# A change to a kernel

A Trainium2 kernel in raw Bass. Each change is traced through the code before it is run; then its result is given, and at the end why.

## The inputs

The reference program's inputs, by name, type and shape:

~~~text
x: float32 [4096, 128]
adj: int32 [4096, 4096]
L0_gnn_W: float32 [128, 128]
L0_gnn_a: float32 [256, 1]
L0_ffn_ln1_w: float32 [128]
L0_ffn_ln2_w: float32 [128]
L0_ffn_wq: float32 [128, 128]
L0_ffn_wk: float32 [64, 128]
L0_ffn_wv: float32 [64, 128]
L0_ffn_wo: float32 [128, 128]
L0_ffn_router_w: float32 [8, 128]
L0_ffn_w1: float32 [8, 341, 128]
L0_ffn_w2: float32 [8, 128, 341]
L0_ffn_w3: float32 [8, 341, 128]
L1_gnn_W_w: float32 [128, 128]
L1_gnn_W_b: float32 [128]
L1_gnn_a: float32 [256, 1]
L1_ffn_router_w1: float32 [128, 64]
L1_ffn_router_b1: float32 [64]
L1_ffn_router_w2: float32 [64, 6]
L1_ffn_router_b2: float32 [6]
L1_ffn_expert_w1: float32 [6, 128, 128]
L1_ffn_expert_b1: float32 [6, 128]
L1_ffn_expert_w2: float32 [6, 128, 128]
L1_ffn_expert_b2: float32 [6, 128]
L1_ffn_expert_w3: float32 [6, 128, 128]
L1_ffn_expert_b3: float32 [6, 128]
L2_gnn_W: float32 [128, 128]
L2_gnn_b: float32 [128]
L2_gnn_a: float32 [128, 1]
L2_ffn_Wg: float32 [128, 8]
L2_ffn_bg: float32 [8]
L2_ffn_bias: float32 [8]
L2_ffn_W1: float32 [8, 128, 256]
L2_ffn_b1: float32 [8, 256]
L2_ffn_W2: float32 [8, 256, 128]
L2_ffn_b2: float32 [8, 128]
L3_gnn_W: float32 [128, 128]
L3_gnn_b_W: float32 [128]
L3_gnn_a_vec: float32 [256]
L3_gnn_b_a: float32 [1]
L3_ffn_Wg: float32 [128, 8]
L3_ffn_bg: float32 [8]
L3_ffn_W1: float32 [8, 128, 256]
L3_ffn_b1: float32 [8, 256]
L3_ffn_W2: float32 [8, 256, 128]
L3_ffn_b2: float32 [8, 128]
~~~

## The kernel

This version passes the check below. Parts that the changes do not touch are left out, as marked.

~~~python
from contextlib import ExitStack, contextmanager
import numpy as np
import concourse.bass as bass
from concourse import mybir
ALU = mybir.AluOpType
ACT = mybir.ActivationFunctionType
AX = mybir.AxisListType
F32 = mybir.dt.float32
BF16 = mybir.dt.bfloat16
U8 = mybir.dt.uint8
I32 = mybir.dt.int32
RMAX = bass.bass_isa.ReduceOp.max
P = 128
N = 4096
D = 128
T = N // P
G = 4
NG = T // G
GW = G * P
IC = 1024
NI = N // IC
NB = IC // P
# ... lines 23 to 28 stand in the diff
    def __init__(self, tensor, width):
        self.tensor, self.width, self.used = tensor, width, 0
    def cut(self, shape, dt=F32, align=1):
        size = {F32: 4, I32: 4, BF16: 2, U8: 1}[dt]
        n = int(np.prod(shape[1:]))
        columns = -(-n * size // 4)
        start = -(-self.used // align) * align
        assert start + columns <= self.width, (shape, start, self.width)
        self.used = start + columns
        flat = self.tensor[0:shape[0], start:start + columns]
        if dt != F32:
            flat = flat.bitcast(dt)[:, 0:n]
        names = [f"d{i}" for i in range(len(shape) - 1)]
        if len(names) > 1:
            flat = flat.rearrange(f"p ({' '.join(names)}) -> p {' '.join(names)}", **dict(zip(names, shape[1:])))
        return flat
@contextmanager
def stage(k):
    marks, before = (k.work.used, k.banks.used), k.nc.snapshot_sems()
    yield
    k.work.used, k.banks.used = marks
# ... lines 50 to 56 left out
def is_later(count):
    return not isinstance(count, int) or count > 0
# ... lines 59 to 62 left out
class LayerNorm:
    def __init__(self, k, name):
        self.k = k
        self.mean2, self.diff, self.m2, self.std = (k.work.cut([P, T]) for _ in range(4))
        self.step_done, self.var_ready, self.std_ready = (
            k.nc.alloc_semaphore(f"{name}_ln_{n}") for n in ("step_done", "var_ready", "std_ready"))
    def vector_part(self, dve):
# ... lines 70 to 73 left out
        nc.vector.tensor_tensor(diff[:], even_mean, odd_mean, ALU.subtract).then_inc(step_done, 1)
        dve.wait_ge(step_done, 1)
        nc.vector.scalar_tensor_tensor(out=diff[:], in0=diff[:], scalar=0.25, in1=diff[:],
                                       op0=ALU.mult, op1=ALU.mult).then_inc(step_done, 1)
        dve.wait_ge(step_done, 2)
        nc.vector.scalar_tensor_tensor(out=k.var[:], in0=m2[:], scalar=1.0 / D, in1=diff[:],
                                       op0=ALU.mult, op1=ALU.add).then_inc(step_done, 1)
# ... lines 81 to 85 left out
        nc.vector.scalar_tensor_tensor(out=k.shift[:], in0=mean2[:], scalar=-0.5, in1=k.rstd[:],
                                       op0=ALU.mult, op1=ALU.mult).then_inc(step_done, 1)
# ... lines 88 to 91 left out
def gnn_layer(k, name, kind, load_adj=False):
    nc, d = k.nc, k.dram
    with stage(k), ExitStack() as ctx:
        sb = lambda shape, dt=F32: k.work.cut(shape, dt)
        t = {
            "V": sb([P, T, VW]),
            "a_row": sb([P, N]) if kind != "tanh" else None,
# ... lines 99 to 104 stand in the diff
def gnn_project(k, name, kind, t):
    nc, x = k.nc, k.x
    V, a_row, b_col, b_exp = t["V"], t["a_row"], t["b_col"], t["b_exp"]
    tanh = kind == "tanh"
    bias = k.dram.get(f"{name}_b_row")
    with stage(k), ExitStack() as ctx:
# ... lines 111 to 117 stand in the diff
        b_row, b_wide, bc = sb([P, D]), sb([P, P]), sb([P, 1])
        ba = sb([P, 1])
        aw_row = sb([P, D])
        const2 = sb([P, 2])
        xn = [sb([P, G, D]) for u in range(2)]
        xT = [sb([P, GW]) for u in range(2)]
# ... lines 124 to 135 stand in the diff
        v_done, v_taken, a_taken = sem("v_done"), sem("v_taken"), sem("a_taken")
        h_ready, h_tanh, h_summed, h_scaled, h_taken = (
# ... lines 138 to 148 stand in the diff
            loads += [(WT[:], dr[f"{name}_WT"]), (a2[:], dr[f"{name}_a2"])]
        if bias is not None:
            loads += [(b_row[:], bias.partition_broadcast(P))]
            if not tanh:
                loads += [(bc[:], dr[f"{name}_b_col"])]
        has_ba = f"{name}_ba" in dr
        if has_ba:
            loads += [(ba[:], dr[f"{name}_ba"].partition_broadcast(P))]
        @block.sync
        def _(sp):
            for out, src in loads:
                sp.dma_start(out, src).then_inc(weights_in, 16)
        @block.gpsimd
        def _(pool):
            nc.gpsimd.memset(V[:, :, D:VW], 1.0).then_inc(ones_set, 1)
            pool.wait_ge(top_ready, 1)
            nc.gpsimd.partition_all_reduce(b_all[:], b_top[:], P, RMAX).then_inc(top_all, 1)
        @block.tensor
        def _(pe):
            def transposes(g, u):
                pe.wait_ge(xn_ready, g + 1)
                if is_later(g - 1):
                    pe.wait_ge(xT_ready, g - 1)
                for j in range(G):
                    last = nc.tensor.transpose(xT_ps[u][:, j * P:(j + 1) * P], xn[u][:, j, :], k.ident[:])
                last.then_inc(tr_done, 1)
            def project(g, u):
                pe.wait_ge(xT_ready, g + 1)
# ... lines 177 to 190 stand in the diff
            pe.wait_ge(weights_in, 16 * len(loads))
            if not tanh:
                nc.tensor.matmul(wa_ps, WT[:], a2[:], start=True, stop=True).then_inc(wa_done, 1)
                if bias is not None:
                    pe.wait_ge(wide_ready, 1)
                    nc.tensor.matmul(c_ps, b_wide[:], a2[:], start=True, stop=True).then_inc(wa_done, 1)
                pe.wait_ge(wa_ready, 1)
# ... lines 198 to 201 left out
                project(u, u)
            with pe.Fori(1, NG // 2 - 1) as i:
                for u in range(2):
                    transposes(i * 2 + (2 + u), u)
                for u in range(2):
                    project(i * 2 + u, u)
            for u in range(2):
                project(NG - 2 + u, u)
            if not tanh:
                pe.wait_ge(vsum_ready, 1)
                nc.tensor.matmul(sum_ps, k.ones[:], v_sum[:], start=True, stop=True).then_inc(sum_done, 1)
        @block.scalar
        def _(act):
            def copy_T(g, u):
                act.wait_ge(tr_done, g + 1)
                if is_later(g - 1):
                    act.wait_ge(v_done, g - 1)
                nc.scalar.activation(xT[u][:], xT_ps[u][:], ACT.Copy).then_inc(xT_ready, 1)
            def take(g, u):
                if tanh:
                    act.wait_ge(h_ready, g + 1)
# ... lines 223 to 229 stand in the diff
                copy_T(u, u)
            for u in range(2):
                copy_T(2 + u, u)
            if not tanh:
                act.wait_ge(const_ready, 1)
            for u in range(2):
                take(u, u)
            with act.Fori(1, NG // 2 - 1) as i:
                for u in range(2):
                    copy_T(i * 2 + (2 + u), u)
                for u in range(2):
                    take(i * 2 + u, u)
# ... lines 242 to 248 stand in the diff
            def link(ins):
                links[0] += 1
                ins.then_inc(chain, 1)
                dve.wait_ge(chain, links[0])
            def normalise(g, u):
                if is_later(g - 1):
                    dve.wait_ge(tr_done, g - 1)
                for j in range(G):
                    at = bass.ds(g * G + j, 1)
                    last = nc.vector.tensor_scalar(xn[u][:, j:j + 1, :], x[:, at, :], k.rstd[:, at], k.shift[:, at],
                                                   ALU.mult, ALU.add)
                last.then_inc(xn_ready, 1)
            def take(g, u):
                dve.wait_ge(v_done, g + 1)
                at = bass.ds(g * G, G)
# ... lines 264 to 277 stand in the diff
                nc.vector.tensor_reduce(h_sum[:, at], h[u][:], AX.X, ALU.add).then_inc(h_summed, 1)
                dve.wait_ge(h_summed, g + 1)
                nc.vector.tensor_tensor(h[u][:], h[u][:], aw_row[:, None, :].to_broadcast([P, G, D]),
                                        ALU.mult).then_inc(h_scaled, 1)
                dve.wait_ge(h_scaled, g + 1)
                nc.vector.tensor_reduce(b_col[:, at], h[u][:], AX.X, ALU.add).then_inc(h_taken, 1)
# ... lines 284 to 295 stand in the diff
                        link(nc.vector.tensor_copy(const2[:], c_ps))
                        nc.vector.tensor_tensor(const2[:, 0:1], const2[:, 0:1], ba[:], ALU.add).then_inc(const_ready, 1)
                    else:
                        nc.vector.tensor_copy(const2[:], c_ps).then_inc(const_ready, 1)
                else:
                    nc.vector.memset(const2[:], 0.0).then_inc(const_ready, 1)
            for u in range(2):
# ... lines 303 to 305 left out
            if tanh:
                for u in range(2):
                    reduce_h(u, u)
            with dve.Fori(1, NG // 2 - 1) as i:
# ... lines 310 to 313 left out
                if tanh:
                    for u in range(2):
                        reduce_h(i * 2 + u, u)
            for u in range(2):
                take(NG - 2 + u, u)
            if tanh:
                for u in range(2):
# ... lines 321 to 349 stand in the diff
    tanh, elu = kind == "tanh", kind == "elu"
    STEPS = 4
    RING = 4
# ... lines 353 to 365 stand in the diff
        mask_ready, act_passed = sem("mask_ready"), sem("act_passed")
        block = ctx.enter_context(nc.Block())
        if load_adj:
            @block.sync
            def _(sp):
                def load(s, jt, ic, u):
                    if is_later(s - (RING - 1)):
                        sp.wait_ge(mask_ready, s - (RING - 1))
                    sp.dma_start(adj[u][:], k.dram["adjT"][bass.ds(jt * P, P), bass.ds(ic * IC, IC)]).then_inc(adj_in[u], 16)
                for u in range(RING):
                    load(u, u, 0, u)
                with sp.Fori(1, T // RING) as i:
                    for u in range(RING):
                        load(i * RING + u, i * RING + u, 0, u)
                with sp.Fori(1, NI) as ic:
                    with sp.Fori(0, T // RING) as i:
                        for u in range(RING):
                            load(ic * T + i * RING + u, i * RING + u, ic, u)
        @block.scalar
        def _(act):
            def exps(ic, i, u):
# ... lines 387 to 399 stand in the diff
                    nc.scalar.activation(low[:], low[:], ACT.Exp).then_inc(low_exp, 1)
            if tanh:
                take(0)
                with act.Fori(1, NI) as ic:
                    take(ic)
            else:
                for u in range(STEPS):
                    exps(0, 0, u)
                with act.Fori(1, T // STEPS) as i:
                    for u in range(STEPS):
                        exps(0, i, u)
                with act.Fori(1, NI) as ic:
# ... lines 412 to 421 left out
                    with act.Fori(2, T // STEPS) as i:
# ... lines 423 to 427 left out
        def _(dve):
            def weights(ic, i, u):
                cols = bass.ds(ic * IC, IC)
                if load_adj:
                    for v in (u, u + 1):
                        dve.wait_ge(adj_in[v], (ic * (T // RING) + i) * 16 + 16)
                        nc.vector.tensor_scalar(mask[:, bass.ds(i * STEPS + v, 1), cols], adj[v][:, None, :], 0.0, None,
                                                ALU.is_gt).then_inc(mask_ready, 1)
                for v in (u, u + 1):
                    s, at = ic * T + i * STEPS + v, bass.ds(i * STEPS + v, 1)
                    if load_adj:
                        dve.wait_ge(mask_ready, s + 1)
                    if is_later(s - 1):
                        dve.wait_ge(p_used, s - 1)
                    if tanh:
                        nc.vector.tensor_copy(p[v % 2][:, None, :], mask[:, at, cols]).then_inc(p_ready, 1)
                    else:
                        dve.wait_ge(e_ready, s + 1)
                        nc.vector.scalar_tensor_tensor(out=p[v % 2][:, None, :], in0=e[v % 2][:, None, :],
                                                       scalar=b_exp[:, at], in1=mask[:, at, cols],
                                                       op0=ALU.max, op1=ALU.mult).then_inc(p_ready, 1)
            def link(n, ins):
# ... lines 450 to 457 stand in the diff
                    link(links + 1, nc.vector.tensor_scalar(lone[:], num[:, :, D], 0.0, None, ALU.is_equal))
                    link(links + 2, nc.vector.scalar_tensor_tensor(out=den[:], in0=lone[:], scalar=float(N), in1=num[:, :, D],
                                                                   op0=ALU.mult, op1=ALU.add))
                    for b in range(NB):
                        nc.vector.scalar_tensor_tensor(out=num[:, b, 0:D], in0=all_sum[:], scalar=lone[:, b:b + 1],
                                                       in1=num[:, b, 0:D], op0=ALU.mult, op1=ALU.add)
                    link(links + 3, nc.vector.reciprocal(inv[:], den[:]))
            def finish_quotients(ic, links):
                before = links + (2 if tanh else 3)
                link(before + 1, nc.vector.tensor_tensor(num[:, :, 0:D], num[:, :, 0:D],
                                                         inv[:, :, None].to_broadcast([P, NB, D]), ALU.mult))
                if elu:
                    nc.vector.tensor_scalar(low[:], num[:, :, 0:D], 0.0, None, ALU.min).then_inc(low_ready, 1)
                    link(before + 2, nc.vector.tensor_scalar(num[:, :, 0:D], num[:, :, 0:D], 0.0, -1.0, ALU.max, ALU.add))
            def finish_x(ic, links):
                tiles = bass.ds(ic * NB, NB)
                if elu:
                    dve.wait_ge(low_exp, ic + 1)
                    link(links + 6, nc.vector.tensor_tensor(num[:, :, 0:D], num[:, :, 0:D], low[:], ALU.add))
                nc.vector.tensor_tensor(x[:, tiles, :], x[:, tiles, :], num[:, :, 0:D], ALU.add).then_inc(x_added, 1)
                dve.wait_ge(x_added, ic + 1)
                for b in range(NB):
                    tile_stats(k, bass.ds(ic * NB + b, 1))
            n_links = 3 if tanh else 6 if elu else 4
            for u in range(0, STEPS, 2):
                weights(0, 0, u)
            with dve.Fori(1, T // STEPS) as i:
                for u in range(0, STEPS, 2):
                    weights(0, i, u)
            with dve.Fori(1, NI) as ic:
# ... lines 488 to 495 left out
                with dve.Fori(2, T // STEPS) as i:
                    for u in range(0, STEPS, 2):
                        weights(ic, i, u)
            last = NI - 1, (NI - 1) * n_links
            finish_denominators(*last)
            finish_quotients(*last)
            finish_x(*last)
        @block.tensor
        def _(pe):
# ... lines 505 to 518 stand in the diff
                    step(ic, i, 0)
                    step(ic, i, 1)
                step(ic, T // 2 - 1, 0)
                step(ic, T // 2 - 1, 1, last=True)
            chunk(0)
            with pe.Fori(1, NI) as ic:
                chunk(ic)
def ffn_spec(s):
    return {
        0: dict(E=8, hidden=[128, 128, 85], kind="gated", router="softmax_norm"),
        1: dict(E=6, hidden=[128], kind="deep", router="softmax_twice"),
        2: dict(E=8, hidden=[128, 128], kind="relu", router="softmax"),
        3: dict(E=8, hidden=[128, 128], kind="gelu", router="mask"),
    }[s]
def ffn_layer(k, s):
    nc, name, spec = k.nc, f"L{s}f", ffn_spec(s)
    with stage(k), ExitStack() as ctx:
        sb = lambda shape, dt=F32: k.work.cut(shape, dt)
        t = {"xT": sb([P, N]), "logits": sb([P, T, spec["E"]]),
# ... lines 538 to 541 left out
def ffn_transpose(k, name, spec, t, src=None):
    nc, x, E = k.nc, k.x if src is None else src, spec["E"]
    deep, gated = spec["kind"] == "deep", spec["kind"] == "gated"
    RH = D // 2
    with stage(k), ExitStack() as ctx:
        sb = lambda shape, dt=F32: k.work.cut(shape, dt)
        sem = lambda n: nc.alloc_semaphore(f"{name}_t_{n}")
        ps = lambda shape: k.banks.cut(shape, align=512)
# ... lines 550 to 557 left out
        xT_ps = [ps([P, GW]) for u in range(2)]
        rh_ps = [ps([RH, GW]) for u in range(2)] if deep else None
        lg_ps = ps([P, 512])
# ... lines 561 to 565 left out
        dr = k.dram
        loads = [(r_w[:], dr[f"{name}_r_w"])]
        loads += [(ln2[:], dr[f"{name}_ln2"])] if gated else [(r_b[:], dr[f"{name}_r_b"].partition_broadcast(P))]
        if deep:
            loads += [(r_w1[:], dr[f"{name}_r_w1"]), (r_b1[:], dr[f"{name}_r_b1"])]
# ... lines 571 to 577 left out
        def _(dve):
# ... lines 579 to 586 left out
            def keep(g, u):
                dve.wait_ge(xs_ready, g + 1)
                nc.vector.tensor_copy(t["xT"][:, bass.ds(g * GW, GW)], xs[u][:]).then_inc(xT_ready, 1)
# ... lines 590 to 601 left out
            dve.wait_ge(weights_in, 16 * len(loads))
# ... lines 603 to 611 left out
        def _(act):
            def copy_T(g, u):
# ... lines 614 to 617 left out
                nc.scalar.activation(xs[u][:], xT_ps[u][:], ACT.Copy, scale=ln2[:] if gated else 1.0).then_inc(xs_ready, 1)
# ... lines 619 to 625 left out
            act.wait_ge(weights_in, 16 * len(loads))
# ... lines 627 to 643 left out
        def _(pe):
# ... lines 645 to 672 left out
            pe.wait_ge(weights_in, 16 * len(loads))
# ... lines 674 to 683 left out
def ffn_route(k, name, spec, t):
    nc, E, router = k.nc, spec["E"], spec["router"]
    logits, gates = t["logits"], t["gates"]
    with stage(k), ExitStack() as ctx:
        sb = lambda shape, dt=F32: k.work.cut(shape, dt)
        sem = lambda n: nc.alloc_semaphore(f"{name}_r_{n}")
        first = sb([P, E])
# ... lines 691 to 700 left out
        def _(act):
            if softmax:
                act.wait_ge(to_exp, 1)
                nc.scalar.activation(score[:], score[:], ACT.Exp).then_inc(exp_done, 1)
            if router in ("softmax", "softmax_twice"):
                act.wait_ge(to_exp, 2 if softmax else 1)
                nc.scalar.activation(two[:], two[:], ACT.Exp).then_inc(exp_done, 1)
        @block.vector
        def _(dve):
            links = [0]
            def link(ins):
                links[0] += 1
                ins.then_inc(chain, 1)
                dve.wait_ge(chain, links[0])
# ... lines 715 to 720 left out
            if softmax:
                reduce(top[0][:], logits[:], ALU.max)
                nc.vector.tensor_tensor(score[:], logits[:], wide(top[0]), ALU.subtract).then_inc(to_exp, 1)
# ... lines 724 to 746 left out
            elif router != "mask":
                nc.vector.tensor_tensor(two[:], top[1][:], top[0][:], ALU.subtract).then_inc(to_exp, 1)
# ... lines 749 to 756 left out
def ffn_experts(k, name, spec, t):
    nc, x, E, kind, hidden = k.nc, k.x, spec["E"], spec["kind"], spec["hidden"]
    xT, gates = t["xT"], t["gates"]
# ... lines 760 to 766 left out
    with stage(k), ExitStack() as ctx:
        sb = lambda shape, dt=F32: k.work.cut(shape, dt)
        sem = lambda n: nc.alloc_semaphore(f"{name}_e_{n}")
        ps = lambda shape: k.banks.cut(shape, align=512)
# ... lines 771 to 787 left out
        dr = k.dram
        loads = [(w_in[:], dr[f"{name}_w_in"]), (w_out[:], dr[f"{name}_w_out"])]
# ... lines 790 to 800 left out
        def _(pe):
            def first_product(c, n):
                e, m = units[n]
                lo, w = sum(hidden[:m]), hidden[m]
# ... lines 805 to 839 left out
            pe.wait_ge(weights_in, 16 * len(loads))
# ... lines 841 to 851 left out
        def _(act):
# ... lines 853 to 875 left out
            act.wait_ge(weights_in, 16 * len(loads))
# ... lines 877 to 891 left out
        def _(dve):
            def product(c, n):
# ... lines 894 to 897 left out
                nc.vector.tensor_tensor(hid[u][0:w, :], act_out[n % 2][0:w, :], up_ps[u][0:w, :], ALU.mult).then_inc(hid_ready, 1)
            n_chain = 2 if bias else 1
            def add(c, e):
                done = (c * E + e) * n_chain
                dve.wait_ge(out_done, (c * E + e) * M + M + HS)
                for b in range(G):
                    at = bass.ds(c * G + b, 1)
                    ins = nc.vector.scalar_tensor_tensor(out=x[:, at, :], in0=y_ps[e % 2][:, b:b + 1, :], scalar=gates[:, at, e:e + 1],
# ... lines 906 to 908 left out
                if bias:
                    for b in range(G):
                        at = bass.ds(c * G + b, 1)
                        ins = nc.vector.scalar_tensor_tensor(out=x[:, at, :], in0=b_out[:, e:e + 1, :], scalar=gates[:, at, e:e + 1],
# ... lines 913 to 920 left out
            dve.wait_ge(weights_in, 16 * len(loads))
            with dve.Fori(0, NG) as c:
# ... lines 923 to 932 left out
                for b in range(G):
                    tile_stats(k, bass.ds(c * G + b, 1))
def ffn0_layer(k):
    nc, name, spec = k.nc, "L0f", ffn_spec(0)
    with stage(k), ExitStack() as ctx:
        sb = lambda shape, dt=F32: k.work.cut(shape, dt)
        dram_r = nc.dram_tensor("r_scratch", (N, D), F32, kind="Internal").ap()
        causal_attention(k, dram_r)
        t = {"xT": sb([P, N]), "logits": sb([P, T, spec["E"]]),
# ... lines 942 to 948 left out
def rms_norm_scale(k, r, dram_r):
    nc = k.nc
    with stage(k), ExitStack() as ctx:
        sem = lambda n: nc.alloc_semaphore(f"rms_{n}")
        square = [k.work.cut([P, G, D]) for u in range(2)]
# ... lines 954 to 971 left out
        def _(dve):
            nc.vector.memset(k.shift[:], 0.0)
            for g in range(NG):
                dve.wait_ge(squared, g + 1)
                nc.vector.tensor_reduce(k.rstd[:, g * G:(g + 1) * G], square[g % 2][:], AX.X, ALU.add).then_inc(reduced, 1)
            dve.wait_ge(reduced, NG)
            nc.vector.tensor_scalar(k.rstd[:], k.rstd[:], 1.0 / D, 1e-6, ALU.mult, ALU.add).then_inc(sum_ready, 1)
            dve.wait_ge(root_ready, 1)
# ... lines 980 to 986 stand in the diff
                "v": k.work.cut([P, T, NKV, HV])}
        q_parts = k.nc.dram_tensor("q_parts", (PARTS, P, N), BF16, kind="Internal").ap()
        k_parts = k.nc.dram_tensor("k_parts", (PARTS, NKV * HD, N), BF16, kind="Internal").ap()
        attention_project(k, kept, q_parts, k_parts)
        attention_attend(k, kept, q_parts, dram_r)
def attention_project(k, kept, q_parts, k_parts):
    nc, x, d, ka, kb, v = k.nc, k.x, k.dram, kept["ka"], kept["kb"], kept["v"]
    scale = 1.0 / float(np.sqrt(np.float32(HD)))
    with stage(k), ExitStack() as ctx:
        sb = lambda shape, dt=F32: k.work.cut(shape, dt)
        sem = lambda n: nc.alloc_semaphore(f"ap_{n}")
        ps = lambda shape: k.banks.cut(shape, align=512)
# ... lines 999 to 1008 left out
        parts = [sb([P, PARTS, GW], BF16), sb([KW, PARTS, GW], BF16)]
        xT_ps = [ps([P, GW]) for u in range(2)]
        ln = LayerNorm(k, "ap")
        f_ps = [ps([P, 2, GW]), ps([P, 2, GW])]
        v_ps = [ps([P, GW]) for u in range(2)]
        weights_in = sem("weights_in")
        tables_in = [sem(f"tables_in{u}") for u in range(2)]
        scaled, rms_ready, ones_set, chain = sem("scaled"), sem("rms_ready"), sem("ones_set"), sem("chain")
        xn_ready, tr_done, xs_ready = sem("xn_ready"), sem("tr_done"), sem("xs_ready")
        f_done, v_done, v_taken = sem("f_done"), sem("v_done"), sem("v_taken")
        rotated, high_ready, rest_ready, mid_ready, parts_ready = (
            sem(n) for n in ("rotated", "high_ready", "rest_ready", "mid_ready", "parts_ready"))
        parts_out, parts_in = [sem("q_out"), sem("k_out")], sem("parts_in")
        block = ctx.enter_context(nc.Block())
        loads = [(w_q[:], d["at_w_q"]), (w_qr[:], d["at_w_qr"]), (w_k[:], d["at_w_k"]), (w_kr[:], d["at_w_kr"]),
                 (w_v[:], d["at_w_v"]), (ln1[:], d["at_ln1"])]
        def tables(sp, c):
            cols = slice(c * GW, (c + 1) * GW)
# ... lines 1027 to 1031 left out
        def _(sp):
            for out, src in loads:
# ... lines 1034 to 1036 left out
            for c in range(NG):
                cols = slice(c * GW, (c + 1) * GW)
# ... lines 1039 to 1059 left out
        def _(pe):
            pe.wait_ge(weights_in, 16 * len(loads))
            for c in range(NG + 1):
# ... lines 1063 to 1069 left out
                if c:
                    last, xT = c - 1, xs[(c - 1) % 2]
                    pe.wait_ge(xs_ready, c)
                    for n, (w, width) in enumerate((((w_q, w_qr), P), ((w_k, w_kr), KW))):
# ... lines 1074 to 1076 left out
                        nc.tensor.matmul(f_ps[n][0:width, 1, :], w[1][:], xT[:], start=True, stop=True).then_inc(f_done, 1)
                    if last >= 2:
                        pe.wait_ge(v_taken, last - 1)
# ... lines 1080 to 1084 left out
        def _(act):
# ... lines 1086 to 1088 left out
            act.wait_ge(weights_in, 16 * len(loads))
            for c in range(NG + 1):
                if c < NG:
# ... lines 1092 to 1094 left out
                    nc.scalar.activation(xs[c % 2][:], xT_ps[c % 2][:], ACT.Copy, scale=ln1[:]).then_inc(xs_ready, 1)
                if c:
                    last = c - 1
                    for n in range(2):
# ... lines 1099 to 1101 left out
                        nc.scalar.activation(parts[n][:, 0, :], full[n][:], ACT.Copy).then_inc(high_ready, 1)
                    for n in range(2):
                        act.wait_ge(rest_ready, 2 * last + n + 1)
                        nc.scalar.activation(parts[n][:, 1, :], rest[n][:], ACT.Copy).then_inc(mid_ready, 1)
        @block.vector
        def _(dve):
            links = [0]
            def link(ins):
                links[0] += 1
                ins.then_inc(chain, 1)
                dve.wait_ge(chain, links[0])
# ... lines 1113 to 1121 left out
            for c in range(NG + 1):
# ... lines 1123 to 1130 left out
                if c:
# ... lines 1132 to 1135 left out
                    for n, (w, mul) in enumerate(((P, scale), (KW, 1.0))):
# ... lines 1137 to 1139 left out
                        nc.vector.scalar_tensor_tensor(out=rest[n][:], in0=f_ps[n][0:w, 1, :], scalar=mul,
                                                       in1=sin[last % 2][0:w, :], op0=ALU.mult, op1=ALU.mult).then_inc(rotated, 1)
                        dve.wait_ge(rotated, 4 * last + 2 * n + 1)
                        nc.vector.tensor_tensor(full[n][:], full[n][:], rest[n][:], ALU.add).then_inc(rotated, 1)
                    for n in range(2):
                        dve.wait_ge(high_ready, 2 * last + n + 1)
                        dve.wait_ge(rotated, 4 * last + 2 * n + 2)
                        nc.vector.tensor_tensor(rest[n][:], full[n][:], parts[n][:, 0, :], ALU.subtract).then_inc(rest_ready, 1)
                    dve.wait_ge(v_done, last + 1)
                    nc.vector.tensor_copy(v[:, last * G:(last + 1) * G, :, 0:HD],
                                          v_ps[last % 2][:, 0:G * KW].rearrange("p (t h e) -> p t h e", t=G, e=HD)).then_inc(v_taken, 1)
                    for n in range(2):
                        dve.wait_ge(rest_ready, 2 * last + n + 1)
                        dve.wait_ge(mid_ready, 2 * last + n + 1)
                        nc.vector.tensor_tensor(parts[n][:, 2, :], rest[n][:], parts[n][:, 1, :], ALU.subtract).then_inc(parts_ready, 1)
def attention_attend(k, kept, q_parts, dram_r):
    nc, x, d, ka, kb, v = k.nc, k.x, k.dram, kept["ka"], kept["kb"], kept["v"]
    with stage(k), ExitStack() as ctx:
        sb = lambda shape, dt=F32: k.work.cut(shape, dt)
        sem = lambda n: nc.alloc_semaphore(f"at_{n}")
        ps = lambda shape: k.banks.cut(shape, align=512)
        SCANS, UNITS = G * NH, G * NKV
# ... lines 1162 to 1174 left out
        s_ps = [ps([P, 2, GW]) for u in range(2)]
        acc = ps([P, NKV, GW])
# ... lines 1177 to 1182 left out
        s_done, p_ready, p_used, chain = sem("s_done"), sem("p_ready"), sem("p_used"), sem("chain")
# ... lines 1184 to 1188 left out
        loads = [(w_o[:], d["at_w_o"]), (tri[:], d["at_tri"]), (triT[:], d["at_triT"])]
# ... lines 1190 to 1221 left out
        def _(pool):
            nc.gpsimd.memset(zeros, 0.0).then_inc(constants_ready, 1)
            def copy_values(c, sc):
                for j in range(G):
                    at = units_before(c) + sc * UNITS + j * NKV
                    if is_later(at - UNITS + NKV):
                        pool.wait_ge(p_used, at - UNITS + NKV)
                    nc.gpsimd.tensor_copy(v_now[:, j, :, :], v[:, bass.ds(sc * G + j, 1), :, :]).then_inc(v_copied, 1)
# ... lines 1230 to 1235 left out
        def _(pe):
            def scan(c, sc, n, diagonal=False):
                b, head = n // NH, n % NH
                at, width = scans_before(c) + sc * SCANS + n, (b + 1) * P if diagonal else GW
# ... lines 1240 to 1247 left out
            def scores(c, sc, n, diagonal=False):
                j, kv = n // NKV, n % NKV
                at, lo = units_before(c) + sc * UNITS + n, j * P if diagonal else 0
# ... lines 1251 to 1259 left out
            def values(c, sc, n, diagonal=False):
# ... lines 1261 to 1264 left out
                lo = j * P if diagonal else 0
                for h in range(2):
                    ins = nc.tensor.matmul(acc[64 * h:64 * h + HV, kv, lo:GW], v_now[:, j, kv, :],
                                           p[kv][:, h, lo:GW], start=False, stop=diagonal and j == G - 1,
                                           skip_group_check=True)
                ins.then_inc(p_used, 1)
# ... lines 1271 to 1284 left out
            nc.tensor.transpose(s_ps[0][0:G * NH, 1, 0:P], top[:], k.ident[:]).then_inc(top_done, 1)
            for c in range(NG):
                if c:
                    pe.wait_ge(sums_copied, NKV * c)
                for kv in range(NKV):
                    nc.tensor.matmul(acc[:, kv, :], zeros, constants[:].rearrange("p n t -> p (n t)"), start=True, stop=False,
                                     skip_group_check=True)
# ... lines 1292 to 1316 left out
                if c + 1 < NG:
                    pe.wait_ge(top_ready, c + 2)
                    nc.tensor.transpose(s_ps[0][0:G * NH, 1, 0:P], top[:], k.ident[:]).then_inc(top_done, 1)
# ... lines 1320 to 1325 left out
        def _(act):
            def exps(c, sc, n, diagonal=False):
                j, kv = n // NKV, n % NKV
                at, lo = units_before(c) + sc * UNITS + n, j * P if diagonal else 0
                act.wait_ge(s_done, at + 1)
                if is_later(at - 1):
                    act.wait_ge(p_used, at - 1)
                nc.scalar.activation(p[kv][:, :, lo:GW], s_ps[kv][:, :, lo:GW], ACT.Exp).then_inc(p_ready, 1)
            def copy_top(c):
# ... lines 1335 to 1337 left out
                nc.scalar.activation(top_row[:], s_ps[0][0:G * NH, 1, 0:P], ACT.Copy, scale=-1.0).then_inc(top_copied, 1)
            act.wait_ge(weights_in, 16 * len(loads))
            nc.scalar.activation(ident16, k.ident[:], ACT.Copy).then_inc(constants_ready, 1)
            nc.scalar.activation(tri16, tri[:], ACT.Copy).then_inc(constants_ready, 1)
            nc.scalar.activation(triT16, triT[:], ACT.Copy).then_inc(constants_ready, 1)
            copy_top(0)
            for c in range(NG):
# ... lines 1345 to 1350 left out
                act.wait_ge(p_used, units_before(c + 1))
                for kv in range(NKV):
                    nc.scalar.activation(sums[kv][:], acc[:, kv, :], ACT.Copy).then_inc(sums_copied, 1)
                act.wait_ge(y_tr_done, c + 1)
                nc.scalar.activation(yT[:], s_ps[0][:, 0, :], ACT.Copy).then_inc(yT_ready, 1)
# ... lines 1356 to 1358 left out
        def _(dve):
            links = [0]
            def link(ins):
                links[0] += 1
                ins.then_inc(chain, 1)
                dve.wait_ge(chain, links[0])
            def greatest(c, sc, n, diagonal=False):
                b, head = n // NH, n % NH
                dve.wait_ge(scan_done, scans_before(c) + sc * SCANS + n + 1)
                nc.vector.tensor_reduce(tops[:, b, head, bass.ds(sc, 1)], scan_ps[n % 2][:, 0:(b + 1) * P if diagonal else GW],
                                        AX.X, ALU.max).then_inc(scan_taken, 1)
            def greatest_of_all(c):
# ... lines 1371 to 1373 left out
                nc.vector.tensor_reduce(top[:].rearrange("p (h b) -> p b h", h=NH), tops[:], AX.X, ALU.max).then_inc(top_ready, 1)
# ... lines 1375 to 1379 left out
            for c in range(NG):
# ... lines 1381 to 1388 left out
                for n in range(SCANS):
                    if n == 2:
# ... lines 1391 to 1394 left out
                        for kv in range(NKV):
                            for h in range(2):
                                ins = nc.vector.tensor_tensor(y[:, :, kv * 2 + h, :], sums_q[kv][:, h, :, 0:HD],
# ... lines 1398 to 1416 left out
def load_all(k):
    nc, parts = k.nc, 4
    with stage(k), ExitStack() as ctx:
# ... lines 1420 to 1422 left out
        tiles = T // parts
# ... lines 1424 to 1448 left out
def program(nc, dram, out, first=0, last=8):
    with ExitStack() as ctx:
        k = Kernel(nc, dram)
        k.out = out
        sb = lambda n, shape, dt=F32: ctx.enter_context(nc.sbuf_tensor(n, shape, dt))
# ... lines 1454 to 1459 left out
        k.banks = Workspace(ctx.enter_context(nc.psum_tensor("banks", [P, BANKS * 512], F32)), BANKS * 512)
# ... lines 1461 to 1471 left out
def lay_out(w):
    c = np.ascontiguousarray
    a = {"x": w["x"], "adjT": c(w["adj"].T), "ident": np.eye(P, dtype=np.float32)}
    for n, W, vec in ((0, w["L0_gnn_W"], w["L0_gnn_a"]), (1, w["L1_gnn_W_w"], w["L1_gnn_a"]),
                      (3, w["L3_gnn_W"].T, w["L3_gnn_a_vec"])):
# ... lines 1477 to 1486 left out
    def outward(W):
        e, h, d = W.shape
        tiles = -(-h // P)
# ... lines 1490 to 1498 left out
    for n, W in (("q", w["L0_ffn_wq"]), ("k", w["L0_ffn_wk"])):
# ... lines 1500 to 1522 left out
def kernel(**inputs):
# ... lines 1524 to 1527 left out
    for name, a in lay_out({n: np.asarray(v) for n, v in inputs.items()}).items():
        arrays[f"in_{name}_dram"] = a
        dram[name] = nc.dram_tensor(f"in_{name}_dram", a.shape, mybir.dt.from_np(a.dtype), kind="ExternalInput").ap()
# ... lines 1531 to 1533 left out
~~~

## The check

Each version is built for the chip and then run in the instruction-level simulator with its race detector on. The run must end, and the outputs must be finite and agree with the reference within bounds. A version can fail by a data race, a semaphore race, a deadlock, NaN or inf, wrong values, a read of memory that it has not written, or a refusal by the build. The simulator fills memory that was never written with NaN and refuses most reads of bytes that still belong to an earlier tile.

## Change 1, to the kernel above

~~~diff
--- before.py
+++ after.py
@@ -23,6 +23,7 @@
 VW = D + 1
 ROW_MAX = 70.0
 EPS = 1e-5
+PARTS = 3
 WORK = 19638
 BANKS = 8
 class Workspace:
@@ -99,6 +100,7 @@
             "b_col": sb([P, T]),
             "b_exp": sb([P, T]),
             "all_sum": sb([P, D]),
+            "V_parts": sb([P, T, PARTS, VW], BF16) if kind == "tanh" else None,
         }
         gnn_project(k, name, kind, t)
         gnn_attend(k, name, kind, t, load_adj)
@@ -111,7 +113,8 @@
         sb = lambda shape, dt=F32: k.work.cut(shape, dt)
         sem = lambda n: nc.alloc_semaphore(f"{name}_{n}")
         ps = lambda shape: k.banks.cut(shape, align=512)
-        W, WT = sb([P, D]), sb([P, D])
+        W_b, WT = sb([P, VW]), sb([P, D])
+        W = W_b[:, 0:D]
         a2 = sb([P, 2])
         wa = sb([P, 2])
         wa_wide = sb([P, P])
@@ -124,12 +127,13 @@
         h = [sb([P, G, D]) for u in range(2)] if tanh else None
         h_sum = sb([P, T]) if tanh else None
         b_top, b_all = sb([P, 1]), sb([P, 1])
-        v_sum = sb([P, D])
+        v_sum, v_part = sb([P, D]), sb([P, NG, D])
+        limit = sb([P, 1])
         xT_ps = [ps([P, GW]) for u in range(2)]
-        v_ps = [ps([P, G, D]) for u in range(2)]
-        a_ps = [ps([P, GW]) for u in range(2)]
+        v_ps = [ps([P, G, 256]) for u in range(2)]
+        a_ps = ps([P, GW])
         s_ps = ps([P, 512])
-        b_ps, wa_ps, c_ps, sum_ps = s_ps[:, 0:T], s_ps[:, 64:66], s_ps[:, 68:70], s_ps[:, 128:128 + D]
+        wa_ps, c_ps, sum_ps = s_ps[:, 64:66], s_ps[:, 68:70], s_ps[:, 128:128 + D]
         weights_in, ones_set = sem("weights_in"), sem("ones_set")
         wa_done, wa_ready, const_ready, wide_ready = (sem(n) for n in ("wa_done", "wa_ready", "const_ready", "wide_ready"))
         xn_ready, tr_done, xT_ready = sem("xn_ready"), sem("tr_done"), sem("xT_ready")
@@ -138,11 +142,15 @@
             sem(n) for n in ("h_ready", "h_tanh", "h_summed", "h_scaled", "h_taken"))
         chain, top_ready, top_all, shifted, exp_ready = (
             sem(n) for n in ("chain", "top_ready", "top_all", "shifted", "exp_ready"))
+        b_taken, v_summed = sem("b_taken"), sem("v_summed")
+        weight_ready, high_ready, v_scaled, rest_ready, mid_ready = (
+            sem(n) for n in ("weight_ready", "high_ready", "v_scaled", "rest_ready", "mid_ready"))
+        V_parts, SPLITS = t["V_parts"], 4
         vsum_ready, sum_done = sem("vsum_ready"), sem("sum_done")
         block = ctx.enter_context(nc.Block())
         ln = LayerNorm(k, name)
         dr = k.dram
-        loads = [(W[:], dr[f"{name}_W"])]
+        loads = [(W, dr[f"{name}_W"])]
         if tanh:
             loads += [(aw_row[:], dr[f"{name}_a_row"].partition_broadcast(P))]
         else:
@@ -177,14 +185,15 @@
                 if is_later(g - 1):
                     pe.wait_ge(v_taken, g - 1)
                     if not tanh:
-                        pe.wait_ge(a_taken, g - 1)
+                        pe.wait_ge(b_taken, g - 1)
+                width = D if tanh else VW
                 for j in range(G):
-                    block_T = xT[u][:, j * P:(j + 1) * P]
-                    last = nc.tensor.matmul(v_ps[u][:, j, :], block_T, W[:], start=True, stop=True)
-                    if not tanh:
-                        nc.tensor.matmul(b_ps[:, bass.ds(g * G + j, 1)], block_T, wa[:, 1:2], start=True, stop=True)
+                    last = nc.tensor.matmul(v_ps[u][:, j, 0:width], xT[u][:, j * P:(j + 1) * P], W_b[:, 0:width],
+                                            start=True, stop=True)
                 if not tanh:
-                    last = nc.tensor.matmul(a_ps[u][:], wa_wide[:], xT[u][:], start=True, stop=True)
+                    if is_later(g):
+                        pe.wait_ge(a_taken, g)
+                    last = nc.tensor.matmul(a_ps[:], wa_wide[:], xT[u][:], start=True, stop=True)
                 last.then_inc(v_done, 1)
             for u in range(2):
                 transposes(u, u)
@@ -223,7 +232,7 @@
                     nc.scalar.activation(h[u][:], h[u][:], ACT.Tanh).then_inc(h_tanh, 1)
                 else:
                     act.wait_ge(v_done, g + 1)
-                    nc.scalar.activation(a_row[:, bass.ds(g * GW, GW)], a_ps[u][:], ACT.Identity,
+                    nc.scalar.activation(a_row[:, bass.ds(g * GW, GW)], a_ps[:], ACT.Identity,
                                          bias=const2[:, 0:1]).then_inc(a_taken, 1)
             ln.scalar_part(act)
             for u in range(2):
@@ -242,7 +251,20 @@
             for u in range(2):
                 take(NG - 2 + u, u)
             act.wait_ge(shifted, 1)
-            nc.scalar.activation(b_exp[:], b_col[:], ACT.Exp, scale=1.0 if tanh else 0.2).then_inc(exp_ready, 1)
+            nc.scalar.activation(b_exp[:], b_exp[:], ACT.Exp, scale=1.0 if tanh else 0.2).then_inc(exp_ready, 1)
+            if tanh:
+                act.wait_ge(weight_ready, 1)
+                act.wait_ge(ones_set, 1)
+                act.wait_ge(v_taken, NG)
+                for n in range(SPLITS + 1):
+                    if n < SPLITS:
+                        for at in range(n * T // SPLITS, (n + 1) * T // SPLITS):
+                            ins = nc.scalar.activation(V_parts[:, at, 0, :], V[:, at, :], ACT.Copy, scale=b_exp[:, at:at + 1])
+                        ins.then_inc(high_ready, 1)
+                    if n:
+                        tiles = slice((n - 1) * T // SPLITS, n * T // SPLITS)
+                        act.wait_ge(rest_ready, n)
+                        nc.scalar.activation(V_parts[:, tiles, 1, :], V[:, tiles, :], ACT.Copy).then_inc(mid_ready, 1)
         @block.vector
         def _(dve):
             links = [0]
@@ -264,14 +286,19 @@
                 if tanh:
                     if is_later(g - 1):
                         dve.wait_ge(h_taken, g - 1)
-                    nc.vector.tensor_tensor(h[u][:], v_ps[u][:], b_row[:, None, :].to_broadcast([P, G, D]),
+                    nc.vector.tensor_tensor(h[u][:], v_ps[u][:, :, 0:D], b_row[:, None, :].to_broadcast([P, G, D]),
                                             ALU.add).then_inc(h_ready, 1)
-                    nc.vector.tensor_copy(V[:, at, 0:D], v_ps[u][:]).then_inc(v_taken, 1)
+                    nc.vector.tensor_copy(V[:, at, 0:D], v_ps[u][:, :, 0:D]).then_inc(v_taken, 1)
                 elif bias is not None:
-                    nc.vector.tensor_tensor(V[:, at, 0:D], v_ps[u][:], b_row[:, None, :].to_broadcast([P, G, D]),
+                    nc.vector.tensor_tensor(V[:, at, 0:D], v_ps[u][:, :, 0:D], b_row[:, None, :].to_broadcast([P, G, D]),
                                             ALU.add).then_inc(v_taken, 1)
                 else:
-                    nc.vector.tensor_copy(V[:, at, 0:D], v_ps[u][:]).then_inc(v_taken, 1)
+                    nc.vector.tensor_copy(V[:, at, 0:D], v_ps[u][:, :, 0:D]).then_inc(v_taken, 1)
+                if not tanh:
+                    nc.vector.tensor_copy(b_col[:, at], v_ps[u][:, :, D]).then_inc(b_taken, 1)
+                    dve.wait_ge(v_taken, g + 1)
+                    nc.vector.tensor_reduce(v_part[:, bass.ds(g, 1), :], V[:, at, 0:D].rearrange("p t d -> p d t"),
+                                            AX.X, ALU.add).then_inc(v_summed, 1)
             def reduce_h(g, u):
                 at = bass.ds(g * G, G)
                 dve.wait_ge(h_tanh, g + 1)
@@ -284,12 +311,18 @@
             ln.vector_part(dve)
             for u in range(2):
                 normalise(u, u)
+            def low_part(dve, n):
+                tiles = slice(n * T // SPLITS, (n + 1) * T // SPLITS)
+                dve.wait_ge(rest_ready, n + 1)
+                dve.wait_ge(mid_ready, n + 1)
+                nc.vector.tensor_tensor(V_parts[:, tiles, 2, :], V[:, tiles, :], V_parts[:, tiles, 1, :], ALU.subtract)
             dve.wait_ge(weights_in, 16 * len(loads))
             if not tanh:
                 if bias is not None:
                     nc.vector.tensor_copy(b_wide[:], bc[:, 0:1].to_broadcast([P, P])).then_inc(wide_ready, 1)
                 dve.wait_ge(wa_done, 1 if bias is None else 2)
                 link(nc.vector.tensor_copy(wa[:], wa_ps))
+                nc.vector.tensor_copy(W_b[:, D:VW], wa[:, 1:2])
                 nc.vector.tensor_copy(wa_wide[:], wa[:, 0:1].to_broadcast([P, P])).then_inc(wa_ready, 1)
                 if bias is not None:
                     if has_ba:
@@ -321,29 +354,43 @@
                     reduce_h(NG - 2 + u, u)
                 dve.wait_ge(h_taken, NG)
             else:
-                dve.wait_ge(v_taken, NG)
-                link(nc.vector.tensor_scalar(b_col[:], b_ps, const2[:, 1:2], None, ALU.add))
+                dve.wait_ge(b_taken, NG)
+                link(nc.vector.tensor_scalar(b_col[:], b_col[:], const2[:, 1:2], None, ALU.add))
             nc.vector.tensor_reduce(b_top[:], b_col[:], AX.X, ALU.max).then_inc(top_ready, 1)
             if not tanh:
-                nc.vector.tensor_reduce(v_sum[:], V[:, :, 0:D].rearrange("p t d -> p d t"), AX.X, ALU.add).then_inc(vsum_ready, 1)
+                dve.wait_ge(v_summed, NG)
+                nc.vector.tensor_reduce(v_sum[:], v_part[:].rearrange("p t d -> p d t"), AX.X, ALU.add).then_inc(vsum_ready, 1)
             dve.wait_ge(top_all, 1)
-            nc.vector.tensor_scalar(b_col[:], b_col[:], b_all[:], None, ALU.subtract).then_inc(shifted, 1)
             if not tanh:
+                link(nc.vector.tensor_scalar(limit[:], b_all[:], -1.0, ROW_MAX / 0.8, ALU.mult, ALU.add))
+                nc.vector.tensor_scalar(b_exp[:], b_col[:], b_all[:], None, ALU.subtract).then_inc(shifted, 1)
+                link(nc.vector.tensor_scalar(b_all[:], b_all[:], 0.2, None, ALU.mult))
+                nc.vector.tensor_scalar(b_col[:], b_col[:], b_all[:], None, ALU.subtract)
                 dve.wait_ge(a_taken, NG)
-                link(nc.vector.tensor_scalar(a_row[:], a_row[:], b_all[:], 0.8, ALU.add, ALU.mult))
-                nc.vector.tensor_scalar(a_row[:], a_row[:], ROW_MAX, None, ALU.min)
+                nc.vector.tensor_scalar(a_row[:], a_row[:], limit[:], None, ALU.min)
                 dve.wait_ge(sum_done, 1)
                 nc.vector.tensor_copy(t["all_sum"][:], sum_ps)
             else:
+                nc.vector.tensor_scalar(b_exp[:], b_col[:], b_all[:], None, ALU.subtract).then_inc(shifted, 1)
                 dve.wait_ge(exp_ready, 1)
                 link(nc.vector.tensor_scalar(h_sum[:], h_sum[:], 0.0, None, ALU.not_equal))
-                link(nc.vector.tensor_tensor(b_exp[:], b_exp[:], h_sum[:], ALU.mult))
+                nc.vector.tensor_tensor(b_exp[:], b_exp[:], h_sum[:], ALU.mult).then_inc(weight_ready, 1)
+                dve.wait_ge(weight_ready, 1)
                 dve.wait_ge(ones_set, 1)
                 dve.wait_ge(v_taken, NG)
-                with dve.Fori(0, T // 4) as i:
-                    for u in range(4):
-                        at = bass.ds(i * 4 + u, 1)
-                        nc.vector.tensor_scalar(V[:, at, :], V[:, at, :], b_exp[:, at], None, ALU.mult)
+                for n in range(SPLITS):
+                    lo, tiles = n * T // SPLITS, slice(n * T // SPLITS, (n + 1) * T // SPLITS)
+                    dve.wait_ge(high_ready, n + 1)
+                    with dve.Fori(0, T // SPLITS // 4) as i:
+                        for u in range(4):
+                            at = bass.ds(i * 4 + (lo + u), 1)
+                            nc.vector.tensor_scalar(V[:, at, :], V[:, at, :], b_exp[:, at], None, ALU.mult).then_inc(v_scaled, 1)
+                    dve.wait_ge(v_scaled, (n + 1) * T // SPLITS)
+                    nc.vector.tensor_tensor(V[:, tiles, :], V[:, tiles, :], V_parts[:, tiles, 0, :],
+                                            ALU.subtract).then_inc(rest_ready, 1)
+                    if n:
+                        low_part(dve, n - 1)
+                low_part(dve, SPLITS - 1)
 def gnn_attend(k, name, kind, t, load_adj):
     nc, x, mask = k.nc, k.x, k.mask
     V, a_row, b_col, b_exp, all_sum = t["V"], t["a_row"], t["b_col"], t["b_exp"], t["all_sum"]
@@ -353,13 +400,19 @@
     with stage(k), ExitStack() as ctx:
         sb = lambda shape, dt=F32: k.work.cut(shape, dt)
         sem = lambda n: nc.alloc_semaphore(f"{name}_m_{n}")
-        p = [sb([P, IC]) for u in range(2)]
+        p = [sb([P, IC], BF16 if tanh else F32) for u in range(2)]
         e = [sb([P, IC]) for u in range(2)] if not tanh else None
         num = sb([P, NB, VW])
         den, lone, inv, lone_inv = (sb([P, NB]) for _ in range(4))
         low = sb([P, NB, D]) if elu else None
         adj = [sb([P, IC], I32) for u in range(RING)] if load_adj else None
-        acc = k.banks.cut([P, NB, 256], align=512)
+        V_parts = t["V_parts"]
+        acc_width = 512 if tanh else 256
+        acc = k.banks.cut([P, NB, acc_width], align=512)
+        per_bank, used = 512 // acc_width, PARTS * VW if tanh else VW
+        num_parts = V[:].rearrange("p t d -> p (t d)")[:, 0:NB * used].rearrange("p (b n d) -> p b n d", b=NB, d=VW) if tanh else None
+        AH = NB // 2
+        half_taken, parts_added = sem("half_taken"), sem("parts_added")
         e_ready, p_ready, p_used, acc_taken = (sem(n) for n in ("e_ready", "p_ready", "p_used", "acc_taken"))
         chain, low_ready, low_exp, x_added = (sem(n) for n in ("chain", "low_ready", "low_exp", "x_added"))
         adj_in = [sem(f"adj_in{u}") for u in range(RING)]
@@ -387,13 +440,17 @@
                 s = ic * T + i * STEPS + u
                 if is_later(s - 1):
                     wait_apart(act, p_ready, s - 1, act_passed)
-                nc.scalar.activation(e[u % 2][:], a_row[:, bass.ds(ic * IC, IC)], ACT.Exp,
+                nc.scalar.activation(e[u % 2][:], a_row[:, bass.ds(ic * IC, IC)], ACT.Exp, scale=0.8,
                                      bias=b_col[:, bass.ds(i * STEPS + u, 1)]).then_inc(e_ready, 1)
             def take(ic):
                 act.wait_ge(p_used, ic * T + T)
                 if is_later(ic):
                     act.wait_ge(x_added, ic)
-                nc.scalar.activation(num[:], acc[:, :, 0:VW], ACT.Copy).then_inc(acc_taken, 1)
+                if tanh:
+                    nc.scalar.activation(num_parts[:, 0:AH, :, :].rearrange("p b n d -> p b (n d)"), acc[:, 0:AH, 0:used],
+                                         ACT.Copy).then_inc(acc_taken, 1)
+                else:
+                    nc.scalar.activation(num[:], acc[:, :, 0:VW], ACT.Copy).then_inc(acc_taken, 1)
             def low_half(ic):
                 if elu:
                     act.wait_ge(low_ready, ic + 1)
@@ -450,8 +507,17 @@
                 ins.then_inc(chain, 1)
                 dve.wait_ge(chain, n)
             def finish_denominators(ic, links):
+                if tanh:
+                    dve.wait_ge(p_used, ic * T + T)
+                    nc.vector.tensor_copy(num_parts[:, AH:NB, :, :].rearrange("p b n d -> p b (n d)"),
+                                          acc[:, AH:NB, 0:used]).then_inc(half_taken, 1)
+                    dve.wait_ge(half_taken, ic + 1)
                 dve.wait_ge(acc_taken, ic + 1)
                 if tanh:
+                    nc.vector.tensor_tensor(num[:], num_parts[:, :, 1, :], num_parts[:, :, 2, :], ALU.add).then_inc(parts_added, 1)
+                    dve.wait_ge(parts_added, ic * 2 + 1)
+                    nc.vector.tensor_tensor(num[:], num[:], num_parts[:, :, 0, :], ALU.add).then_inc(parts_added, 1)
+                    dve.wait_ge(parts_added, ic * 2 + 2)
                     link(links + 1, nc.vector.tensor_scalar(den[:], num[:, :, D], 1e-37, None, ALU.max))
                     link(links + 2, nc.vector.reciprocal(inv[:], den[:]))
                 else:
@@ -505,14 +571,17 @@
             def step(ic, i, u, first=False, last=False):
                 s = ic * T + i * 2 + u
                 pe.wait_ge(p_ready, s + 1)
+                at = bass.ds(i * 2 + u, 1)
                 for b in range(NB):
-                    ins = nc.tensor.matmul(acc[:, b, 0:VW], p[u][:, b * P:(b + 1) * P], V[:, bass.ds(i * 2 + u, 1), :],
-                                           start=first and b % 2 == 0, stop=last, skip_group_check=True)
+                    ins = nc.tensor.matmul(acc[:, b, 0:used], p[u][:, b * P:(b + 1) * P], V_parts[:, at, :, :] if tanh else V[:, at, :],
+                                           start=first and b % per_bank == 0, stop=last, skip_group_check=True)
                 ins.then_inc(p_used, 1)
                 return ins
             def chunk(ic):
                 if is_later(ic):
                     pe.wait_ge(acc_taken, ic)
+                    if tanh:
+                        pe.wait_ge(half_taken, ic)
                 step(ic, 0, 0, first=True)
                 step(ic, 0, 1)
                 with pe.Fori(1, T // 2 - 1) as i:
@@ -980,7 +1049,6 @@
             nc.vector.reciprocal(k.rstd[:], k.rstd[:])
 NH, NKV, HD = 4, 2, 32
 HV = HD + 1
-PARTS = 3
 def causal_attention(k, dram_r):
     with stage(k):
         kept = {"ka": k.work.cut([P, NKV, N], BF16), "kb": k.work.cut([2 * HD + 1, NKV, N], BF16),
~~~

### Trace

1. The diff, in order.
 - `PARTS = 3` moves up the file.
 - `V_parts`, [P, 32, 3, 129] BF16, is cut for tanh only.
 - `W` becomes columns 0:128 of `W_b` [P, 129].
 - New tiles are `v_part` and `limit`. `v_ps` widens to [P, 4, 256] twice, `a_ps` shrinks from two tiles to one, and `b_ps` goes.
 - New semaphores are `b_taken`, `v_summed`, `weight_ready`, `high_ready`, `v_scaled`, `rest_ready` and `mid_ready`.
 - `project` waits on `b_taken` g - 1 instead of `a_taken` g - 1, folds b into column 128, and waits on `a_taken` g before the product into `a_ps`.
 - ACT `take` reads the single `a_ps`. The final Exp works on `b_exp`, and a tanh split loop is added.
 - DVE `take` adds the `b_col` copy and partial sums. `low_part`, the `W_b` column copy and a new tail are added.
 - Attend: BF16 `p` for tanh, `acc` stride 512, `num_parts` over `V`, `half_taken`, `parts_added`, and `scale=0.8` in the Exp.

2. Space, largest new use, tanh project. Outer columns are 4128 + 32 + 32 + 128 + 6192 = 10512. The inner tiles are 389 for the weights, 388 for the row and bias tiles, 3072 for `xn`, `xT` and `h`, and 34 + 1153 + 128 for the rest, which is 5164. The total is 15676 against 19638. The attend stage with `e`, `low` and `adj` keeps its old sizes. No refusal arises here.

3. PSUM in project: `xT_ps` 2 banks, `v_ps` 2 x 1024 columns = 4 banks, `a_ps` 1, `s_ps` 1, which is 8. Row j=1 of `v_ps` starts at 256 and ends at 385, inside its bank. Two products share a bank, each with `start=True`. The Trainium skill's page on PSUM says such a start clears bits and not data, and each group is a single matmul, so nothing is lost. In attend for tanh, `acc` has 8 banks with 387 columns used, and `b % per_bank` with per_bank 1 starts each bank.

4. Does column 128 of `W_b` have a writer before PE reads it? `nc.vector.tensor_copy(W_b[:, D:VW], wa[:, 1:2])` follows the link on `wa`, and the next DVE instruction increments `wa_ready`. The Trainium skill's PSUM page calls the VectorE queue strict FIFO, and PE has `pe.wait_ge(wa_ready, 1)` before its projects. The tanh case uses width D and never touches the column. Closed.

5. Reuse of `v_ps[u]`: PE at g waits for `v_taken` and `b_taken` at g - 1. For g=2 that is 1 each, so group 0 has been read by both copies. For g=7 it is 6, covering group 5 in slot 1. Closed.

6. Reuse of the single `a_ps`: for g=1 the line `if is_later(g): pe.wait_ge(a_taken, g)` waits for 1, so ACT has read group 0. At g=4 it waits for 4 and at g=7 for 7. The contents are protected. The new wait also has to be reachable, and it now applies already at g=1, where no `a_taken` wait stood before. Does ACT reach `take(0)` without needing project(1)?

7. ACT order as printed: `ln.scalar_part`, copy_T(0), copy_T(1), then `for u in range(2): copy_T(2 + u, u)`, then the `const_ready` wait, then take(0) and take(1). Inside `copy_T(g, u)` stands `if is_later(g - 1): act.wait_ge(v_done, g - 1)`.
 - copy_T(0): g - 1 = -1, no wait on `v_done`.
 - copy_T(1): g - 1 = 0, no wait.
 - copy_T(2): waits for `v_done` >= 1.
 - copy_T(3): waits for `v_done` >= 2.

8. PE order for a kind other than tanh: transposes 0 and 1, the weight products, some omitted lines, then project(0) and project(1).
 - project(0): `xT_ready` >= 1 holds. `is_later(0)` is false, so no `a_taken` wait. The last matmul brings `v_done` to 1.
 - ACT passes copy_T(2) once `tr_done` is 3, then sits in copy_T(3) for `v_done` >= 2.
 - project(1): `xT_ready` >= 2 holds. `is_later(1)` is true, so PE waits for `a_taken` >= 1 ahead of the product whose `then_inc(v_done, 1)` would give 2.
 
 The only increment of `a_taken` is in ACT `take`, which lies after copy_T(3) in ACT's own stream.

9. Can another line break the cycle? `v_done` is raised once per project, by `last.then_inc(v_done, 1)`, and `last` is reassigned to the `a_ps` product, so the four `v_ps` matmuls raise nothing. The PE reorder window that the Trainium skill describes only pulls weight loads forward, and semaphore waits are not passed. Omitted PE lines 198 to 201 sit before `project(u, u)`. Whatever transposes they hold, they cannot raise `a_taken`, which is an ACT increment. DVE take(0) runs, but DVE take(1) waits for `v_done` >= 2 as well. With the former two `a_ps` tiles, project(1) had no `a_taken` wait, which is why the same ACT order ran. The cycle is PE at `a_taken` 1, ACT at `v_done` 2, on every schedule.

10. Remaining algebra. The exponent was 0.8(a + B) + b - B, and is now 0.8a + b - 0.2B. The clip a <= 70/0.8 - B matches the old limit. `b_exp` is exp(0.2(b - B)). `b_all` is read by the `b_exp` instruction before the scaling by 0.2, and the link orders the later use. These values agree.

11. tanh split: ACT writes part 0 of quarter n from the unscaled `V`, and DVE scales that quarter only after `high_ready` n + 1. `v_scaled` reaches 8(n + 1), the value waited for. `rest_ready` then gates part 1, and `low_part` waits for both. ACT at n=1 issues its high copies before waiting `rest_ready` 1, so no cycle forms. `num_parts` takes 8 x 387 = 3096 of 4128 columns of `V`, which tanh attend no longer reads as values. PE waits for both halves through `acc_taken` and `half_taken`.

12. Weighing: the operands are legal in the lines shown, and no space or bank fault precedes the cycle. The first layer of a kind other than tanh should stop in its project stage at group 1, with ACT in copy_T(3) and PE before the second `a_ps` product. It is certain on every schedule, so the forecast is a deadlock.

Verdict before the run: it deadlocks (chance of passing: 3 in 100).

### Result

The version deadlocked.

~~~text
DeadlockException: Deadlock detected!
simulate(): machine quiescent with 14 timeline(s) still parked — deadlock:
  Core 0: PE waits for ACT, ACT waits for PE.
  The program has branches, so an instruction said to be still to come may never run.
  Core 0: PE is stuck at I-416 (Matmult, kernel.py:196): L0g_a_taken (Sem111) is 0 and must be >= 1. ACT I-502 (Activation, kernel.py:235) would add 1, but comes 2 instructions after I-499, where ACT is stuck; 5 more instructions would add to it.
  Core 0: ACT is stuck at I-499 (Activation, kernel.py:228): L0g_v_done (Sem109) is 1 and must be >= 2. PE I-416 (Matmult, kernel.py:196) would add 1, but PE is stuck at it; 4 more instructions would add to it.
  Core 0: PL is stuck at I-375 (PartitionAllReduce, kernel.py:173): L0g_top_ready (Sem118) is 0 and must be >= 1. DVE I-809 (TensorReduce, kernel.py:359) woul
~~~

## Trying a fix

Steps 7 to 9 found it: PE at I-416 needs L0g_a_taken 1 (it is 0) for project(1), while ACT at I-499, copy_T(3), needs L0g_v_done 2 (it is 1). The Fori repeats the order, so both places must take group g before copy_T(g + 3).

~~~diff
--- before.py
+++ after.py
@@ -238,14 +238,12 @@
             for u in range(2):
                 copy_T(u, u)
-            for u in range(2):
-                copy_T(2 + u, u)
             if not tanh:
                 act.wait_ge(const_ready, 1)
             for u in range(2):
+                copy_T(2 + u, u)
                 take(u, u)
             with act.Fori(1, NG // 2 - 1) as i:
                 for u in range(2):
                     copy_T(i * 2 + (2 + u), u)
-                for u in range(2):
                     take(i * 2 + u, u)
             for u in range(2):
~~~

copy_T(g + 2) needs only project(g), and take(g) then raises a_taken to g + 1 before ACT waits for project(g + 1). The constants need no later copy. For tanh, take(g) needs DVE take(g), which likely does not depend on copy_T(g + 3). Counts and space stay. A remaining risk is attend, where left-out DVE lines place the half copy relative to PE's half_taken wait; the deadlock hid that stage. Chance of passing: 86 in 100.

The patched version passed the check.

The run confirms that the reordered ACT stream completes in the simulator; the patched version was not run on a chip. The patch cures the fault and keeps the single `a_ps`. It gives up copying group g + 3 ahead of take(g), and adds order that tanh does not need; the `const_ready` wait also moves ahead of copy_T(2) without need. The prologue and loop changes were not tested apart. "copy_T(g + 2) needs only project(g)" is false: `act.wait_ge(tr_done, g + 1)` inside `copy_T` also asks for that group's transposes. The forecast's readings of DVE's order in tanh and in attend were guesses at left-out lines; the pass fits both.

## Why change 1 failed

The rule that decides the case comes from the code: a wait can be met only if the increment it needs does not lie, in its own engine's stream, behind a wait that depends on this one. Before the change `project` waited for `a_taken` g - 1 and had two tiles, so project(1) needed no take and ACT could copy groups 2 and 3 before take(0). With one tile the take of group g has to come before the copy that waits for project(g + 1). The failing version was not run on a chip, but neither of the two waits can be met on any schedule, so it would hang too.

The trace in hindsight. The forecast was right. Steps 6 to 9 decided it, above all step 8. Step 2's sums recount to 10512, 5164 and 15676, and step 11's to 3096 of 4128. Step 8 ran past omitted PE lines between the weight products and `project(u, u)`; ACT's stop at the `v_done` wait of copy_T(3) shows that group 3's transposes had completed. The failing run does not reach the tanh split of step 11 or the tail algebra of step 10, but the patched version keeps both unchanged and passes.

To carry over. When a buffer gets fewer slots and its reuse wait asks for a later release, as here from g - 1 to g, follow both engines through the first groups and one pass of the loop. Check that the consumer reaches each release without needing an increment that sits behind the wait for that release.
